# A change to a kernel

A Trainium2 kernel in Tile for eight cores. Each change is traced through the code before it is run; then its result is given, and at the end why.

## The inputs

From the reference program:

~~~python
kernel_name = 'mk_sandwich_d1_jaxref_r4_856e08'
~~~

The reference program's inputs, by name, type and shape, before any split over the cores:

~~~text
L0_attn_hidden_states: bfloat16 [4, 1024, 512]
L0_attn_W_in: bfloat16 [512, 2048]
L0_attn_b_in: bfloat16 [2048]
L0_attn_conv_w: bfloat16 [4, 1024]
L0_attn_conv_b: bfloat16 [1024]
L0_attn_W_x: bfloat16 [1024, 160]
L0_attn_W_dt: bfloat16 [128, 1024]
L0_attn_b_dt: bfloat16 [1024]
L0_attn_W_out: bfloat16 [1024, 512]
L0_attn_b_out: bfloat16 [512]
L0_attn_a_log: bfloat16 [1024, 16]
L0_attn_d_param: bfloat16 [1024]
L0_ffn_SU_ug: bfloat16 [512]
L0_ffn_SU_dp: bfloat16 [2048]
L0_ffn_Wscale_ug: bfloat16 [4096]
L0_ffn_Wscale_dp: bfloat16 [512]
L0_ffn_W_up: bfloat16 [2048, 512]
L0_ffn_W_gate: bfloat16 [2048, 512]
L0_ffn_W_down: bfloat16 [512, 2048]
~~~

## The kernel

This version passes the check below.

~~~python
import numpy as np
import ml_dtypes
from concourse import mybir
import concourse.bass as bass
AF = mybir.ActivationFunctionType
ALU = mybir.AluOpType
BF = mybir.dt.bfloat16
F32 = mybir.dt.float32
G = [list(range(8))]
W8 = ("core_a", "core_b", "hbm")
EPS = 1e-5
def input_shard_spec():
    return {
        "L0_attn_conv_w": (None, W8),
        "L0_attn_conv_b": (W8,),
        "L0_attn_W_x": (W8, None),
        "L0_attn_W_dt": (None, W8),
        "L0_attn_b_dt": (W8,),
        "L0_attn_a_log": (W8, None),
        "L0_attn_d_param": (W8,),
        "L0_ffn_W_up": (W8, None),
        "L0_ffn_W_gate": (W8, None),
        "L0_ffn_W_down": (W8, None),
        "L0_ffn_Wscale_dp": (W8,),
    }
def _had(n):
    h = np.array([[1.0]], dtype=np.float32)
    while h.shape[0] < n:
        h = np.block([[h, h], [h, -h]])
    return h
def kernel(tc, ins, outs):
    nc = tc.nc
    out = outs[0]
    I = {k.split("_", 2)[2]: v for k, v in ins.items()}
    x = I["hidden_states"]
    consts = np.zeros((128, 320), dtype=np.float32)
    consts[:, 0:128] = np.eye(128)
    consts[:, 128:256] = _had(128)
    consts[np.arange(128), 256 + np.arange(128) % 64] = 1.0
    table = nc.inline_tensor(consts.astype(ml_dtypes.bfloat16), name="consts")
    H4 = _had(4)
    pid = nc.sync.partition_id()
    from contextlib import ExitStack
    with ExitStack() as es:
        cp = es.enter_context(tc.sbuf_pool(name="cp", bufs=1))
        wp = es.enter_context(tc.sbuf_pool(name="wp", bufs=2))
        psm = es.enter_context(tc.psum_pool(name="psm", bufs=2))
        psd = es.enter_context(tc.psum_pool(name="psd", bufs=2))
        psy = es.enter_context(tc.psum_pool(name="psy", bufs=1))
        dp = es.enter_context(tc.tile_pool(name="dp", bufs=2, space=bass.MemoryType.DRAM))
        def misc(name, dt=F32, n=512):
            return psm.tile([128, n], dt, name=name, tag="misc")
        cst = cp.tile([128, 320], BF, name="cst")
        nc.scalar.dma_start(out=cst[:], in_=table[:])
        ident, had, mask = cst[:, 0:128], cst[:, 128:256], cst[:, 256:320]
        xo = cp.tile([128, 4, 512], BF, name="xo")
        for b0, b1 in ((0, 1), (1, 4)):
            for h in range(2):
                nc.sync.dma_start(
                    out=xo[64 * h:64 * h + 64, b0:b1, :],
                    in_=x[b0:b1, bass.ds(pid * 64 + 512 * h, 64), :].rearrange("b q f -> q b f"),
                )
            if b0 == 0:
                wi = cp.tile([128, 4, 256], BF, name="wi")
                bi = cp.tile([128, 2], BF, name="bi")
                for g in range(2):
                    nc.sync.dma_start(
                        out=wi[:, :, 128 * g:128 * g + 128],
                        in_=I["W_in"][:, bass.ds(pid * 128 + 1024 * g, 128)].rearrange("(c p) d -> p c d", p=128),
                    )
                for g in range(2):
                    nc.sync.dma_start(out=bi[:, g:g + 1], in_=I["b_in"][bass.ds(pid * 128 + 1024 * g, 128)].rearrange("(p o) -> p o", o=1))
        vec = cp.tile([128, 7], BF, name="vec")
        nc.scalar.dma_start(out=vec[:, 0:4], in_=I["conv_w"][:, :].rearrange("k d -> d k"))
        for j, k in enumerate(("conv_b", "b_dt", "d_param")):
            nc.scalar.dma_start(out=vec[:, 4 + j:5 + j], in_=I[k][:].rearrange("(p o) -> p o", o=1))
        wx = cp.tile([128, 160], BF, name="wx")
        nc.scalar.dma_start(out=wx[:], in_=I["W_x"][:, :])
        wdt = cp.tile([128, 128], BF, name="wdt")
        nc.sync.dma_start(out=wdt[:], in_=I["W_dt"][:, :])
        alog = cp.tile([128, 16], BF, name="alog")
        nc.sync.dma_start(out=alog[:], in_=I["a_log"][:, :])
        wo = cp.tile([128, 8, 512], BF, name="wo")
        bo = cp.tile([1, 512], BF, name="bo")
        wuwd = wp.tile([128, 4096], BF, name="wuwd", tag="og", bufs=1)
        wu = wuwd[:, 0:2048].rearrange("p (i f) -> p i f", i=4)
        wdn = wuwd[0:64, 2048:4096]
        fv = cp.tile([128, 38], BF, name="fv")
        wsd = cp.tile([64, 1], BF, name="wsd")
        def late_loads_1():
            for g, k in enumerate(("W_up", "W_gate")):
                nc.sync.dma_start(out=wu[:, 2 * g:2 * g + 2, :], in_=I[k][:, :].rearrange("(i p) f -> p i f", p=128))
            nc.sync.dma_start(out=fv[:, 36:38], in_=I["Wscale_ug"][bass.ds(pid * 256 + 2048, 256)].rearrange("(c p) -> p c", p=128))
            nc.sync.dma_start(out=wdn, in_=I["W_down"][:, :])
            nc.sync.dma_start(out=wsd[:], in_=I["Wscale_dp"][:].rearrange("(p o) -> p o", o=1))
        def late_loads_2():
            nc.sync.dma_start(out=fv[:, 0:4], in_=I["SU_ug"][:].rearrange("(c p) -> p c", p=128))
            nc.sync.dma_start(out=fv[:, 4:20], in_=I["SU_dp"][:].rearrange("(c p) -> p c", p=128))
            nc.sync.dma_start(out=fv[:, 20:36], in_=I["Wscale_ug"][0:2048].rearrange("(c p) -> p c", p=128))
            nc.sync.dma_start(out=bo[:], in_=I["b_out"][:].rearrange("(o f) -> o f", o=1))
            for j in range(4):
                nc.sync.dma_start(out=wo[:, 2 * j:2 * j + 2, :], in_=I["W_out"][256 * j:256 * j + 256, :].rearrange("(c p) f -> p c f", p=128))
        nhalf = cp.tile([128, 4], F32, name="nhalf")
        nc.vector.memset(nhalf[:], -0.5)
        ones = cp.tile([1, 128], BF, name="ones")
        nc.vector.memset(ones[:], 1.0)
        hid = [cp.tile([128, 1027], BF, name=f"hid{i}") for i in range(2)]
        for hh in hid:
            nc.vector.memset(hh[:, 0:3], 0.0)
        pay = cp.tile([128, 256], BF, name="pay")
        nc.vector.memset(pay[:, 128:256], 0.0)
        vecf = cp.tile([128, 7], F32, name="vecf")
        diag = cp.tile([128, 5, 128], BF, name="diag")
        A = cp.tile([128, 16], F32, name="A")
        mean1 = cp.tile([128, 4], F32, name="mean1")
        nmean1 = cp.tile([128, 4], F32, name="nmean1")
        rstd1 = cp.tile([128, 4], F32, name="rstd1")
        S = {}
        W = {}
        def small(name, n=1):
            return wp.tile([128, n], F32, name=name, tag=name)
        def ln1_stats(b0, b1):
            v1 = small("v1", 4)
            for b in range(b0, b1):
                st = small("st", 6)
                mv = small("mv", 2)
                nc.vector.bn_stats(st[:], xo[:, b, :])
                nc.vector.bn_aggr(mv[:], st[:])
                nc.vector.tensor_copy(mean1[:, b:b + 1], mv[:, 0:1])
                nc.vector.tensor_scalar(v1[:, b:b + 1], mv[:, 1:2], EPS, None, ALU.add)
            nc.gpsimd.tensor_tensor(rstd1[:, b0:b1], v1[:, b0:b1], nhalf[:, b0:b1], ALU.pow)
            nc.vector.tensor_scalar(nmean1[:, b0:b1], mean1[:, b0:b1], -1.0, None, ALU.mult)
        def collective(key, outs_, sems=1):
            c = tc.collective(replica_groups=G, shared_outs=[t[:] for t in outs_], sems=sems, stream=key)
            S[key] = (c, c.__enter__())
            return S[key][1]
        def close(key):
            S.pop(key)[0].__exit__(None, None, None)
        def a_norm(b):
            xn = wp.tile([128, 512], BF, name="xn", tag="xn", bufs=1)
            nc.vector.tensor_scalar(xn[:], xo[:, b, :], mean1[:, b:b + 1], rstd1[:, b:b + 1], ALU.subtract, ALU.mult)
            pt = psm.tile([128, 4, 128], BF, name="pt", tag="misc")
            for c in range(4):
                nc.tensor.transpose(pt[:, c, :], xn[:, 128 * c:128 * c + 128], ident)
            xt = wp.tile([128, 4, 128], BF, name="xt", tag="xt", bufs=1)
            nc.scalar.copy(xt[:], pt[:])
            S["xt", b] = xt
        def c1_ready(b):
            S["xg", b] = wp.tile([128, 8, 4, 128], BF, name="xg", tag="xg", bufs=1)
            collective("c1", [S["xg", b]])
        def c1_go(b):
            cc, xg = S["c1"][1], S["xg", b]
            inc = cc.remote_dma_broadcast_einops(
                xg[:].rearrange("p r c q -> p r (c q)"), S.pop(("xt", b))[:].rearrange("p c q -> p (c q)"),
                remote_sem=cc.sems[0], repeat="R p f -> S p R f")
            cc.wait_inc(cc.sems[0], inc, acquire=[xg[:]])
            close("c1")
        def a_hid(b):
            hd, xg = hid[b % 2], S["xg", b]
            for h in range(2):
                if h:
                    yield 1
                ph = misc("ph")
                for c in range(4):
                    nc.tensor.matmul(ph[:].rearrange("p (r q) -> p r q", r=8), wi[:, c, 0:128],
                                     xg[:, :, c, 64 * h:64 * h + 64], start=c == 0, stop=c == 3)
                nc.scalar.activation(hd[:, 3 + 512 * h:515 + 512 * h], ph[:], AF.Identity, bias=bi[:, 0:1])
        def a_conv(b):
            hd = hid[b % 2]
            cv = S["cv", b] = wp.tile([128, 8, 2, 64], BF, name="cv", tag="cv")
            for h in range(2):
                pc = misc("pc")
                for k in range(4):
                    nc.tensor.matmul(pc[:], diag[:, k, :], hd[:, k + 512 * h:k + 512 * h + 512], start=k == 0, stop=k == 3)
                if h == 0:
                    yield 1
                nc.scalar.activation(cv[:, :, h, :], pc[:].rearrange("p (s q) -> p s q", s=8), AF.Silu, bias=vec[:, 4:5])
        def a_gate(b):
            xg = S.pop(("xg", b))
            sg = S["sg", b] = wp.tile([128, 1024], BF, name="sg", tag="sg")
            for h in range(2):
                pg = misc("pg")
                for c in range(4):
                    nc.tensor.matmul(pg[:].rearrange("p (r q) -> p r q", r=8), wi[:, c, 128:256],
                                     xg[:, :, c, 64 * h:64 * h + 64], start=c == 0, stop=c == 3)
                nc.scalar.activation(sg[:, 512 * h:512 * h + 512], pg[:], AF.Silu, bias=bi[:, 1:2])
        def a_xp(b):
            xp = S["xp", b] = wp.tile([128, 8, 160], BF, name="xp", tag="xp", bufs=1)
            cvr = S["cv", b][:].rearrange("p s h q -> p s (h q)")
            for s0, s1 in ((0, 3), (3, 6), (6, 8)):
                pp = misc("pp")
                for s in range(s0, s1):
                    nc.tensor.matmul(pp[:, 160 * (s - s0):160 * (s - s0) + 160], cvr[:, s, :], wx[:], start=True, stop=True)
                nc.scalar.copy(xp[:, s0:s1, :].rearrange("p s f -> p (s f)"), pp[:, 0:160 * (s1 - s0)])
        def c2_ready(b):
            S["xr", b] = wp.tile([128, 8, 160], BF, name="xr", tag="xr", bufs=1)
            collective("c2", [S["xr", b]])
        def c2_go(b):
            cc, xr = S["c2"][1], S["xr", b]
            inc = cc.remote_dma_broadcast_einops(xr[:], S.pop(("xp", b))[:], remote_sem=cc.sems[0], rearrange="R p S f -> S p R f")
            cc.wait_inc(cc.sems[0], inc, acquire=[xr[:]])
            close("c2")
        def a_red(b):
            xr = S.pop(("xr", b))
            pr = misc("pr")
            for r in range(8):
                nc.tensor.matmul(pr[:, 0:128], xr[:, r, 0:128], ident, start=r == 0, stop=r == 7)
            for r in range(8):
                nc.tensor.matmul(pr[0:16, 128:256], xr[:, r, 144:160], ident, start=r == 0, stop=r == 7)
            for r in range(8):
                nc.tensor.matmul(pr[:, 256:272], ident, xr[:, r, 128:144], start=r == 0, stop=r == 7)
            yield 1
            nc.scalar.copy(pay[:, 0:128], pr[:, 0:128])
            nc.scalar.copy(pay[0:16, 128:256], pr[0:16, 128:256])
            bd = S["bd", b] = wp.tile([128, 16, 64], BF, name="bd", tag="xp", bufs=1)
            nc.vector.tensor_tensor(bd[:], pr[:, 256:272, None].to_broadcast([128, 16, 64]),
                                    mask[:, None, :].to_broadcast([128, 16, 64]), ALU.mult)
        def c3_ready(b):
            S["pyg", b] = wp.tile([128, 8, 256], BF, name="pyg", tag="pyg", bufs=1)
            S["bdg", b] = [wp.tile([128, 8, 4, 64], BF, name="bdg", tag="bdg", bufs=6) for _ in range(4)]
            collective("c3", [S["pyg", b]] + S["bdg", b], sems=2)
        def c3_go(b):
            cc, pyg, bdg, bd = S["c3"][1], S["pyg", b], S["bdg", b], S.pop(("bd", b))
            i0 = cc.remote_dma_broadcast_einops(pyg[:], pay[:], remote_sem=cc.sems[0], repeat="R p f -> S p R f")
            i1 = [cc.remote_dma_broadcast_einops(
                bdg[j][:].rearrange("p r n t -> p r (n t)"), bd[:, 4 * j:4 * j + 4, :].rearrange("p n t -> p (n t)"),
                remote_sem=cc.sems[1], repeat="R p f -> S p R f") for j in range(4)]
            cc.wait_inc(cc.sems[0], i0, acquire=[pyg[:]])
            cc.wait_inc(cc.sems[1], sum(i1), acquire=[t[:] for t in bdg])
            close("c3")
        def a_cd(b):
            pyg = S["pyg", b]
            cd = S["cd", b] = dp.tile([16, 1024], BF, name="cd", tag="cd")
            for h in range(2):
                nc.sync.dma_start(
                    out=cd[:, 512 * h:512 * h + 512].rearrange("n (r q) -> n r q", r=8),
                    in_=pyg[0:16, :, 128 + 64 * h:192 + 64 * h])
        def a_cb(b, j):
            t = S["cb", b, j] = wp.tile([128, 2, 1024], BF, name="cb", tag="cb", bufs=4)
            nc.sync.dma_start(
                out=t[:].rearrange("p n t -> p (n t)"),
                in_=S["cd", b][2 * j:2 * j + 2, :].rearrange("n t -> (n t)").rearrange("(o f) -> o f", o=1).to_broadcast([128, 2048]))
        def a_delta(b):
            pyg = S["pyg", b]
            dl = S["dl", b] = wp.tile([128, 1024], F32, name="dl", tag="dl")
            for h in range(2):
                pd = misc("pd")
                nc.tensor.matmul(pd[:].rearrange("p (r q) -> p r q", r=8), wdt[:], pyg[:, :, 64 * h:64 * h + 64], start=True, stop=True)
                nc.scalar.activation(dl[:, 512 * h:512 * h + 512], pd[:], AF.Softplus, bias=vec[:, 5:6])
        def a_dx(b):
            dx = S["dx", b] = wp.tile([128, 8, 2, 64], BF, name="dx", tag="dx", bufs=1)
            nc.vector.tensor_tensor(dx[:].rearrange("p r h q -> p h r q"), S["dl", b][:].rearrange("p (h r q) -> p h r q", h=2, r=8),
                                    S["cv", b][:].rearrange("p r h q -> p h r q"), ALU.mult)
        def a_dxt(b):
            px = psm.tile([128, 8, 128], BF, name="px", tag="misc")
            dxr = S.pop(("dx", b))[:].rearrange("p r h q -> p r (h q)")
            for r in range(8):
                nc.tensor.transpose(px[:, r, :], dxr[:, r, :], ident)
            dxt = S["dxt", b] = wp.tile([128, 8, 128], BF, name="dxt", tag="dxt")
            nc.scalar.copy(dxt[:], px[:])
        def p_up_scale():
            wsg = cp.tile([128, 2], F32, name="wsg")
            nc.vector.tensor_scalar(wsg[:], fv[:, 36:38], float(512 ** -0.5), None, ALU.mult)
            for i in range(2):
                nc.vector.tensor_scalar(wu[:, 2 + i, :], wu[:, 2 + i, :], wsg[:, i:i + 1], None, ALU.mult)
        def p_up_t():
            wos = S["wos"] = wp.tile([128, 4, 2, 256], BF, name="wos", tag="act", bufs=2)
            for i in range(4):
                pw = psm.tile([128, 4, 128], BF, name="pw", tag="misc")
                for c in range(4):
                    nc.tensor.transpose(pw[:, c, :], wu[:, i, 128 * c:128 * c + 128], ident)
                nc.scalar.copy(wos[:, :, i // 2, 128 * (i % 2):128 * (i % 2) + 128], pw[:])
        def c6_ready():
            W["wug"] = cp.tile([128, 8, 4, 2, 256], BF, name="wug")
            collective("c6", [W["wug"]])
        def c6_go():
            cc, wug = S["c6"][1], W["wug"]
            inc = cc.remote_dma_broadcast_einops(
                wug[:].rearrange("p r c g i -> p r (c g i)"), S.pop("wos")[:].rearrange("p c g i -> p (c g i)"),
                remote_sem=cc.sems[0], repeat="R p f -> S p R f")
            cc.wait_inc(cc.sems[0], inc, acquire=[wug[:]])
            close("c6")
        def p_dn_scale():
            wsf = cp.tile([64, 1], F32, name="wsf")
            nc.vector.tensor_copy(wsf[:], wsd[:])
            nc.vector.tensor_scalar(wdn, wdn, wsf[:, 0:1], None, ALU.mult)
        def p_dn_t():
            pw = psm.tile([128, 16, 64], BF, name="pw2", tag="misc")
            for c in range(16):
                nc.tensor.transpose(pw[:, c, :], wdn[:, 128 * c:128 * c + 128], ident[0:64, 0:64])
            b0 = S["b0"] = wp.tile([128, 1024], F32, name="b0", tag="act", bufs=2)
            nc.scalar.copy(b0[:], pw[:].rearrange("p c o -> p (c o)"))
        def p_dn_fly(eng):
            b0 = S.pop("b0")
            b1 = wp.tile([128, 1024], F32, name="b1", tag="da", bufs=3)
            bb = S["bb"] = wp.tile([128, 1024], BF, name="bb", tag="fo", bufs=1)
            src, dst = b0, b1
            for s in range(4):
                hh = 64 << s
                d = bb if s == 3 else dst
                sv = src[:].rearrange("p (a two f) -> p a two f", two=2, f=hh)
                dv = d[:].rearrange("p (a two f) -> p a two f", two=2, f=hh)
                eng.tensor_tensor(dv[:, :, 0, :], sv[:, :, 0, :], sv[:, :, 1, :], ALU.add)
                eng.tensor_tensor(dv[:, :, 1, :], sv[:, :, 0, :], sv[:, :, 1, :], ALU.subtract)
                src, dst = d, src
        def p_dn_h():
            rsc = cp.tile([128, 16], F32, name="rsc")
            nc.vector.tensor_tensor(rsc[:], fv[:, 4:20], fv[:, 20:36], ALU.mult)
            nc.vector.tensor_scalar(rsc[:], rsc[:], float(2.0 ** -10), None, ALU.mult)
            wdo = S["wdo"] = wp.tile([128, 16, 64], BF, name="wdo", tag="x1", bufs=1)
            bb = S.pop("bb")
            for h in range(2):
                ph = misc("phd")
                nc.tensor.matmul(ph[:], had, bb[:, 512 * h:512 * h + 512], start=True, stop=True)
                nc.vector.tensor_tensor(wdo[:, 8 * h:8 * h + 8, :], ph[:].rearrange("p (c o) -> p c o", c=8),
                                        rsc[:, 8 * h:8 * h + 8, None].to_broadcast([128, 8, 64]), ALU.mult)
        def c7_ready():
            W["wdg"] = cp.tile([128, 8, 16, 64], BF, name="wdg")
            collective("c7", [W["wdg"]])
        def c7_go():
            cc, wdg = S["c7"][1], W["wdg"]
            inc = cc.remote_dma_broadcast_einops(
                wdg[:].rearrange("p r c o -> p r (c o)"), S.pop("wdo")[:].rearrange("p c o -> p (c o)"),
                remote_sem=cc.sems[0], repeat="R p f -> S p R f")
            cc.wait_inc(cc.sems[0], inc, acquire=[wdg[:]])
            close("c7")
        def p_hsu():
            suf = cp.tile([128, 8], F32, name="suf")
            nc.vector.tensor_copy(suf[:, 0:4], fv[:, 0:4])
            nc.vector.tensor_scalar(suf[:, 4:8], fv[:, 0:4], -1.0, None, ALU.mult)
            hsu = W["hsu"] = cp.tile([128, 8, 128], BF, name="hsu")
            for j in range(8):
                nc.vector.tensor_scalar(hsu[:, j, :], had, suf[:, j:j + 1], None, ALU.mult)
        def p_wo():
            ws = cp.tile([128, 8], F32, name="ws")
            nc.vector.tensor_reduce(ws[:], wo[:], mybir.AxisListType.X, ALU.add)
            nc.vector.tensor_scalar(ws[:], ws[:], 1.0 / 512, None, ALU.mult)
            for r in range(8):
                nc.vector.tensor_scalar(wo[:, r, :], wo[:, r, :], ws[:, r:r + 1], None, ALU.subtract)
            bs = cp.tile([1, 1], F32, name="bs")
            nc.vector.tensor_reduce(bs[:], bo[:], mybir.AxisListType.X, ALU.add)
            nc.vector.tensor_scalar(bs[:], bs[:], 1.0 / 512, None, ALU.mult)
            nc.vector.tensor_scalar(bo[:], bo[:], bs[:, 0:1], None, ALU.subtract)
        def rstd_of(ss, tag):
            ve = small(tag + "e")
            rs = small(tag + "r")
            nc.vector.tensor_scalar(ve[:], ss[:], 1.0 / 512, EPS, ALU.mult, ALU.add)
            yield 1
            nc.gpsimd.tensor_tensor(rs[:], ve[:], nhalf[:, 0:1], ALU.pow)
            return rs
        def c4_ready(b):
            S["yr", b] = wp.tile([128, 8, 128], BF, name="yr", tag="yr", bufs=1)
            collective("c4", [S["yr", b]])
        def c4_go(b):
            cc, yr = S["c4"][1], S["yr", b]
            inc = cc.remote_dma_broadcast_einops(yr[:], S.pop(("yg", b))[:], remote_sem=cc.sems[0], rearrange="R p S f -> S p R f")
            cc.wait_inc(cc.sems[0], inc, acquire=[yr[:]])
            close("c4")
        def f_mid(b):
            yr = S.pop(("yr", b))
            po = misc("po")
            nc.tensor.matmul(po[:], ones[:], bo[:], start=True, stop=False)
            for r in range(8):
                nc.tensor.matmul(po[:], yr[:, r, :], wo[:, r, :], start=False, stop=r == 7)
            jk = wp.tile([128, 512], BF, name="jk", tag="sf")
            ss = small("ss2")
            nc.scalar.activation(jk[:], po[:], AF.Square, accum_out=ss[:])
            rs2 = yield from rstd_of(ss, "l2")
            x1 = S["x1", b] = wp.tile([128, 512], F32, name="x1", tag="x1", bufs=1)
            nc.vector.scalar_tensor_tensor(x1[:], po[:], rs2[:, 0:1], xo[:, b, :], ALU.mult, ALU.add)
            yield 1
            jk = wp.tile([128, 512], BF, name="jk", tag="sf")
            ss = small("ss3")
            nc.scalar.activation(jk[:], x1[:], AF.Square, bias=nmean1[:, b:b + 1], accum_out=ss[:])
            rs3 = yield from rstd_of(ss, "l3")
            xm = wp.tile([128, 512], BF, name="xm", tag="xn", bufs=1)
            nc.vector.tensor_scalar(xm[:], x1[:], mean1[:, b:b + 1], rs3[:, 0:1], ALU.subtract, ALU.mult)
            yield 1
            pt = psm.tile([128, 4, 128], BF, name="pt2", tag="misc")
            for c in range(4):
                nc.tensor.transpose(pt[:, c, :], xm[:, 128 * c:128 * c + 128], ident)
            xt = wp.tile([128, 4, 128], BF, name="xt2", tag="xt", bufs=1)
            nc.scalar.copy(xt[:], pt[:])
            yield 1
            ph = misc("phx")
            for k in range(4):
                for c in range(4):
                    nc.tensor.matmul(ph[:, 128 * k:128 * k + 128], W["hsu"][:, c + (0 if H4[k, c] > 0 else 4), :],
                                     xt[:, c, :], start=c == 0, stop=c == 3)
            hx = S["hx", b] = wp.tile([128, 4, 128], BF, name="hx", tag="hx", bufs=1)
            nc.scalar.copy(hx[:], ph[:].rearrange("p (k q) -> p k q", k=4))
            S["act", b] = wp.tile([128, 16, 128], BF, name="act", tag="act", bufs=2)
        def f_gu(b, g0):
            hx, act = S["hx", b], S["act", b]
            sfs = []
            def proj(g, grp):
                pq = misc("pq")
                for j in range(4):
                    ch = 4 * grp + j
                    for c in range(4):
                        nc.tensor.matmul(pq[:, 128 * j:128 * j + 128],
                                         W["wug"][:, ch // 2, c, g, 128 * (ch % 2):128 * (ch % 2) + 128],
                                         hx[:, c, :], start=c == 0, stop=c == 3)
                return pq
            for grp in (g0, g0 + 1):
                pq = proj(1, grp)
                sf = wp.tile([128, 512], BF, name="sf", tag="sf")
                nc.scalar.activation(sf[:], pq[:], AF.Silu)
                sfs.append(sf)
            yield 1
            for grp, sf in zip((g0, g0 + 1), sfs):
                pq = proj(0, grp)
                nc.vector.tensor_tensor(act[:, 4 * grp:4 * grp + 4, :].rearrange("p c q -> p (c q)"), pq[:], sf[:], ALU.mult)
        def f_down(b):
            act = S.pop(("act", b))
            pf = misc("pf")
            for c in range(16):
                nc.tensor.matmul(pf[:].rearrange("p (r o) -> p r o", r=8), act[:, c, :], W["wdg"][:, :, c, :], start=c == 0, stop=c == 15)
                if c == 7:
                    yield 1
            st = small("st", 6)
            mv = small("mv", 2)
            nc.vector.bn_stats(st[:], pf[:])
            nc.vector.bn_aggr(mv[:], st[:])
            ve = small("l4e")
            rs = small("l4r")
            nc.vector.tensor_scalar(ve[:], mv[:, 1:2], EPS, None, ALU.add)
            yield 1
            nc.gpsimd.tensor_tensor(rs[:], ve[:], nhalf[:, 0:1], ALU.pow)
            fo = wp.tile([128, 512], F32, name="fo", tag="fo", bufs=1)
            nc.vector.tensor_scalar(fo[:], pf[:], mv[:, 0:1], rs[:, 0:1], ALU.subtract, ALU.mult)
            ob = S["ob", b] = wp.tile([128, 512], BF, name="ob", tag="ob", bufs=1)
            nc.vector.tensor_tensor(ob[:], fo[:], S.pop(("x1", b))[:], ALU.add)
        def c5_ready(b):
            S["og", b] = wp.tile([128, 8, 512], BF, name="og", tag="og", bufs=1)
            collective("c5", [S["og", b]])
        def c5_go(b):
            cc, og = S["c5"][1], S["og", b]
            inc = cc.remote_dma_broadcast_einops(og[:], S.pop(("ob", b))[:], remote_sem=cc.sems[0], repeat="R p f -> S p R f")
            cc.wait_inc(cc.sems[0], inc, acquire=[og[:]])
            close("c5")
        def f_store(b):
            og = S.pop(("og", b))
            for h in range(2):
                nc.sync.dma_start(
                    out=out[b, 512 * h:512 * h + 512, :].rearrange("(r q) f -> q r f", r=8),
                    in_=og[64 * h:64 * h + 64, :, :])
        def s_exp(g):
            b, n = divmod(g, 16)
            da = S["da", g] = wp.tile([128, 1024], F32, name="da", tag="da", bufs=3)
            nc.scalar.activation(da[:], S["dl", b][:], AF.Exp, scale=A[:, n:n + 1])
        def s_dbx(g):
            b, n = divmod(g, 16)
            pb = S["pb", g] = psd.tile([128, 1024], F32, name="pb", tag="pb")
            dxt, bdg = S["dxt", b], S["bdg", b]
            for r in range(8):
                for h in range(2):
                    nc.tensor.matmul(pb[:, 512 * h + 64 * r:512 * h + 64 * r + 64],
                                     dxt[64 * h:64 * h + 64, r, :], bdg[n // 4][64 * h:64 * h + 64, r, n % 4, :], start=True, stop=True)
        def s_scan(g):
            hs = S["hs", g] = wp.tile([128, 1024], BF, name="hs", tag="hs", bufs=3)
            nc.vector.tensor_tensor_scan(hs[:], S.pop(("da", g))[:], S.pop(("pb", g))[:], 0.0, ALU.mult, ALU.add)
        def s_hc(g, eng):
            b, n = divmod(g, 16)
            hc = S["hc", g] = wp.tile([128, 1024], BF, name="hc", tag="hc", bufs=2)
            eng.tensor_tensor(hc[:], S.pop(("hs", g))[:], S["cb", b, n // 2][:, n % 2, :], ALU.mult)
        def s_sum(g):
            b, n = divmod(g, 16)
            if n == 0:
                ya = S["ya"] = psy.tile([128, 1024], F32, name="ya", tag="ya")
                for h in range(2):
                    nc.tensor.matmul(ya[:, 512 * h:512 * h + 512].rearrange("p (s q) -> p s q", s=8), diag[:, 4, :],
                                     S["cv", b][:, :, h, :], start=True, stop=False)
            hc = S.pop(("hc", g))
            for h in range(2):
                nc.tensor.matmul(S["ya"][:, 512 * h:512 * h + 512], ident, hc[:, 512 * h:512 * h + 512], start=False, stop=n == 15)
        def s_yg(b):
            yg = S["yg", b] = wp.tile([128, 8, 128], BF, name="yg", tag="yg", bufs=1)
            nc.vector.tensor_tensor(yg[:].rearrange("p s (h q) -> p h s q", h=2),
                                    S.pop("ya")[:].rearrange("p (h s q) -> p h s q", h=2, s=8),
                                    S["sg", b][:].rearrange("p (h s q) -> p h s q", h=2, s=8), ALU.mult)
        ET = mybir.EngineType
        with tc.manual_schedule(engines={ET.PE, ET.Activation, ET.DVE, ET.Pool, ET.SP}):
            late_loads_1()
            ln1_stats(0, 1)
            a_norm(0)
            c1_ready(0)
            nc.scalar.activation(A[:], alog[:], AF.Exp)
            c1_go(0)
            nc.vector.tensor_copy(vecf[:], vec[:])
            for j in range(5):
                nc.vector.tensor_scalar(diag[:, j, :], ident, vecf[:, (0, 1, 2, 3, 6)[j]:(1, 2, 3, 4, 7)[j]], None, ALU.mult)
            nc.vector.tensor_scalar(A[:], A[:], -1.0, None, ALU.mult)
            ln1_stats(1, 4)
            p_up_scale()
            p_dn_scale()
            list(a_hid(0))
            c2_ready(0)
            list(a_conv(0))
            a_xp(0)
            c2_go(0)
            late_loads_2()
            a_gate(0)
            p_dn_t()
            p_dn_fly(nc.vector)
            c3_ready(0)
            list(a_red(0))
            c3_go(0)
            a_norm(1)
            p_up_t()
            a_cd(0)
            a_delta(0)
            a_dx(0)
            a_dxt(0)
            for j in range(4):
                a_cb(0, j)
            s_exp(0)
            s_exp(1)
            s_dbx(0)
            c1_ready(1)
            c1_go(1)
            p_dn_h()
            p_hsu()
            side = {}
            def at(g, f, *a):
                side.setdefault(g, []).append((f, a))
            def run(g):
                todo = sorted(side.pop(g, []), key=lambda e: getattr(e[0], '__name__', '')[-3:] != "_go")
                while todo:
                    f, a = todo.pop(0)
                    it = f if a is None else f(*a)
                    if it is not None:
                        k = next(it, 0)
                        if k:
                            side.setdefault(g + k, []).append((it, None))
            def now(f, *a):
                it = f(*a)
                if it is not None:
                    for _ in it:
                        pass
            at(0, p_wo)
            at(0, c6_ready)
            at(1, c6_go)
            at(5, c7_ready)
            at(6, c7_go)
            for b in range(4):
                o = 16 * b
                for j in range(4, 8):
                    at(o + 2 * j - 7, a_cb, b, j)
                if b < 3:
                    at(o + 0, a_hid, b + 1)
                    at(o + 2, a_conv, b + 1)
                    at(o + 3, a_gate, b + 1)
                    at(o + 4, a_xp, b + 1)
                    at(o + 4, c2_ready, b + 1)
                    at(o + 5, c2_go, b + 1)
                    at(o + 7, a_red, b + 1)
                    at(o + 8, c3_ready, b + 1)
                    at(o + 9, c3_go, b + 1)
                    at(o + 11, a_cd, b + 1)
                    at(o + 11, a_delta, b + 1)
                    at(o + 12, a_dx, b + 1)
                    at(o + 13, a_dxt, b + 1)
                    for j in range(4):
                        at(o + (12, 13, 14, 15)[j], a_cb, b + 1, j)
                    if b < 2:
                        at(o + 11, a_norm, b + 2)
                        at(o + 12, c1_ready, b + 2)
                        at(o + 13, c1_go, b + 2)
                if b < 3:
                    f = o + 16
                    at(f + 1, s_yg, b)
                    at(f + 1, c4_ready, b)
                    at(f + 2, c4_go, b)
                    at(f + 5, f_mid, b)
                    at(f + 12, f_gu, b, 0)
                    at(f + 14, f_gu, b, 2)
                    at(f + 16, f_down, b)
                    at(f + 18, c5_ready, b)
                    at(f + 19, c5_go, b)
                    at(f + 22, f_store, b)
            for g in range(64):
                if g + 2 < 64:
                    s_exp(g + 2)
                if g + 1 < 64:
                    s_dbx(g + 1)
                s_scan(g)
                if g > 1:
                    s_sum(g - 2)
                run(g)
                s_hc(g, nc.vector if g == 63 else nc.gpsimd)
            s_sum(62)
            s_sum(63)
            while side:
                run(min(side))
            c4_ready(3)
            s_yg(3)
            c4_go(3)
            now(f_mid, 3)
            now(f_gu, 3, 0)
            now(f_gu, 3, 2)
            c5_ready(3)
            now(f_down, 3)
            c5_go(3)
            f_store(3)
~~~

## The check

Each version is built for the chip and then run in the instruction-level simulator with its race detector on. The run must end, and the outputs must be finite and agree with the reference within bounds. A version can fail by a data race, a semaphore race, a deadlock, NaN or inf, wrong values, a read of memory that it has not written, or a refusal by the build. The simulator fills memory that was never written with NaN and refuses most reads of bytes that still belong to an earlier tile. Tile gives a tile its slot at its first write; tiles of one tag take their slots in the order in which the code first writes them, while other ready work may be reordered; a deadlock over slots is found when the kernel is built.

## Change 1, to the kernel above

~~~diff
--- before.py
+++ after.py
@@ -168,12 +168,14 @@
         def a_conv(b):
             hd = hid[b % 2]
             cv = S["cv", b] = wp.tile([128, 8, 2, 64], BF, name="cv", tag="cv")
+            pcs = []
             for h in range(2):
                 pc = misc("pc")
                 for k in range(4):
                     nc.tensor.matmul(pc[:], diag[:, k, :], hd[:, k + 512 * h:k + 512 * h + 512], start=k == 0, stop=k == 3)
-                if h == 0:
-                    yield 1
+                pcs.append(pc)
+            yield 1
+            for h, pc in enumerate(pcs):
                 nc.scalar.activation(cv[:, :, h, :], pc[:].rearrange("p (s q) -> p s q", s=8), AF.Silu, bias=vec[:, 4:5])
         def a_gate(b):
             xg = S.pop(("xg", b))
@@ -362,12 +364,14 @@
             nc.tensor.matmul(po[:], ones[:], bo[:], start=True, stop=False)
             for r in range(8):
                 nc.tensor.matmul(po[:], yr[:, r, :], wo[:, r, :], start=False, stop=r == 7)
+            yield 1
             jk = wp.tile([128, 512], BF, name="jk", tag="sf")
             ss = small("ss2")
             nc.scalar.activation(jk[:], po[:], AF.Square, accum_out=ss[:])
+            x1 = S["x1", b] = wp.tile([128, 512], F32, name="x1", tag="x1", bufs=1)
+            nc.scalar.copy(x1[:], po[:])
             rs2 = yield from rstd_of(ss, "l2")
-            x1 = S["x1", b] = wp.tile([128, 512], F32, name="x1", tag="x1", bufs=1)
-            nc.vector.scalar_tensor_tensor(x1[:], po[:], rs2[:, 0:1], xo[:, b, :], ALU.mult, ALU.add)
+            nc.vector.scalar_tensor_tensor(x1[:], x1[:], rs2[:, 0:1], xo[:, b, :], ALU.mult, ALU.add)
             yield 1
             jk = wp.tile([128, 512], BF, name="jk", tag="sf")
             ss = small("ss3")
@@ -402,8 +406,9 @@
                                          W["wug"][:, ch // 2, c, g, 128 * (ch % 2):128 * (ch % 2) + 128],
                                          hx[:, c, :], start=c == 0, stop=c == 3)
                 return pq
-            for grp in (g0, g0 + 1):
-                pq = proj(1, grp)
+            pqs = [proj(1, grp) for grp in (g0, g0 + 1)]
+            yield 1
+            for pq in pqs:
                 sf = wp.tile([128, 512], BF, name="sf", tag="sf")
                 nc.scalar.activation(sf[:], pq[:], AF.Silu)
                 sfs.append(sf)
@@ -418,17 +423,19 @@
                 nc.tensor.matmul(pf[:].rearrange("p (r o) -> p r o", r=8), act[:, c, :], W["wdg"][:, :, c, :], start=c == 0, stop=c == 15)
                 if c == 7:
                     yield 1
+            fo = wp.tile([128, 512], F32, name="fo", tag="fo", bufs=1)
+            nc.scalar.copy(fo[:], pf[:])
+            yield 1
             st = small("st", 6)
             mv = small("mv", 2)
-            nc.vector.bn_stats(st[:], pf[:])
+            nc.vector.bn_stats(st[:], fo[:])
             nc.vector.bn_aggr(mv[:], st[:])
             ve = small("l4e")
             rs = small("l4r")
             nc.vector.tensor_scalar(ve[:], mv[:, 1:2], EPS, None, ALU.add)
             yield 1
             nc.gpsimd.tensor_tensor(rs[:], ve[:], nhalf[:, 0:1], ALU.pow)
-            fo = wp.tile([128, 512], F32, name="fo", tag="fo", bufs=1)
-            nc.vector.tensor_scalar(fo[:], pf[:], mv[:, 0:1], rs[:, 0:1], ALU.subtract, ALU.mult)
+            nc.vector.tensor_scalar(fo[:], fo[:], mv[:, 0:1], rs[:, 0:1], ALU.subtract, ALU.mult)
             ob = S["ob", b] = wp.tile([128, 512], BF, name="ob", tag="ob", bufs=1)
             nc.vector.tensor_tensor(ob[:], fo[:], S.pop(("x1", b))[:], ALU.add)
         def c5_ready(b):
@@ -525,7 +532,7 @@
             def at(g, f, *a):
                 side.setdefault(g, []).append((f, a))
             def run(g):
-                todo = sorted(side.pop(g, []), key=lambda e: getattr(e[0], '__name__', '')[-3:] != "_go")
+                todo = sorted(side.pop(g, []), key=lambda e: 1 if e[1] is None else 0 if e[0].__name__.endswith("_go") else 2)
                 while todo:
                     f, a = todo.pop(0)
                     it = f if a is None else f(*a)
@@ -545,6 +552,7 @@
             at(6, c7_go)
             for b in range(4):
                 o = 16 * b
+                f = o + 16
                 for j in range(4, 8):
                     at(o + 2 * j - 7, a_cb, b, j)
                 if b < 3:
@@ -555,7 +563,7 @@
                     at(o + 4, c2_ready, b + 1)
                     at(o + 5, c2_go, b + 1)
                     at(o + 7, a_red, b + 1)
-                    at(o + 8, c3_ready, b + 1)
+                    at(o + 7, c3_ready, b + 1)
                     at(o + 9, c3_go, b + 1)
                     at(o + 11, a_cd, b + 1)
                     at(o + 11, a_delta, b + 1)
@@ -564,21 +572,19 @@
                     for j in range(4):
                         at(o + (12, 13, 14, 15)[j], a_cb, b + 1, j)
                     if b < 2:
-                        at(o + 11, a_norm, b + 2)
-                        at(o + 12, c1_ready, b + 2)
-                        at(o + 13, c1_go, b + 2)
-                if b < 3:
-                    f = o + 16
+                        at(o + 12, a_norm, b + 2)
+                        at(o + 13, c1_ready, b + 2)
+                        at(o + 14, c1_go, b + 2)
+                    at(f + 0, c4_ready, b)
                     at(f + 1, s_yg, b)
-                    at(f + 1, c4_ready, b)
                     at(f + 2, c4_go, b)
                     at(f + 5, f_mid, b)
                     at(f + 12, f_gu, b, 0)
-                    at(f + 14, f_gu, b, 2)
-                    at(f + 16, f_down, b)
-                    at(f + 18, c5_ready, b)
-                    at(f + 19, c5_go, b)
-                    at(f + 22, f_store, b)
+                    at(f + 15, f_gu, b, 2)
+                    at(f + 18, f_down, b)
+                    at(f + 21, c5_ready, b)
+                    at(f + 22, c5_go, b)
+                    at(f + 25, f_store, b)
             for g in range(64):
                 if g + 2 < 64:
                     s_exp(g + 2)
~~~

### Trace

1. The diff, hunk by hunk.
   - `a_conv`: both `pc` tiles (PSUM tag "misc") are filled by PE, then `yield 1`, then both Silu reads.
   - `f_mid`: a `yield 1` after the `po` matmuls; `x1` (tag "x1", bufs=1) is written by an ACT copy of `po`, then updated in place by DVE.
   - `f_gu`: both gate projections fill "misc" tiles, then `yield 1`, then the two Silu reads into "sf".
   - `f_down`: ACT copies `pf` into `fo` (tag "fo"), one more yield, and DVE reads `fo`.
   - `run`: the sort key becomes `_go` 0, resumed generators 1, new calls 2.
   - `f = o + 16` moves up, and the f entries sit under the existing `if b < 3`.
   - `c3_ready` moves from o+8 to o+7.
   - `a_norm`/`c1_ready`/`c1_go` move to o+12/13/14, `c4_ready` to f+0, second `f_gu` to f+15, `f_down` to f+18, `c5_ready`/`c5_go`/`f_store` to f+21/22/25.

2. New operands. `nc.scalar.copy(x1[:], po[:])` and `nc.scalar.copy(fo[:], pf[:])` read F32 PSUM and write F32 SBUF on ScalarE, which the Trainium skill's PSUM page permits. `bn_stats` now reads `fo` in SBUF, written just before by that copy. Both in-place DVE updates use one access pattern for source and destination. Legal.

3. `x1` and "xt"/"xn" sharing. Can `x1` of one batch be written before the previous batch's is consumed? `f_down(0)` starts at 34 and resumes at 35, 36, 37; the last resume reads `x1(0)`. `f_mid(1)` starts at 37 with matmuls only, and writes `x1(1)` at 38. For `x1(0)`, written at 22, the earlier tenant `wdo` was sent by `c7_go` at 6. `f_mid(0)` uses "xn" at 25 to 26 and "xt" at 26 to 27, and `a_norm(3)` takes them at 28. These close by program order.

4. `c3_ready` at o+7. "bdg" has 6 slots and takes 4 per batch, so batch 1 needs batch 0's `bdg[0]` and `bdg[1]`. They serve n=0..7. `s_dbx(g + 1)` for n=7 is written at g=6, one step before `c3_ready(1)` at 7. "pyg" of batch 0 was last read by the prologue's `a_cd(0)` and `a_delta(0)`. This closes.

5. The new sort key. `e[1] is None` marks a resumed generator; calls without arguments carry `()`, which is not None, so `p_wo` and `c6_ready` reach key 2 properly. The sort is stable, so new calls keep insertion order. For one g, entries made by loop pass b-1 therefore stand ahead of those made by pass b.

6. The "misc" tag has two slots: `psm` has `bufs=2`. A third tile's first write needs the reads of one of the two held tiles finished. `tc.manual_schedule(engines={ET.PE, ET.Activation, ET.DVE, ET.Pool, ET.SP})` covers every compute engine, so instructions are taken in the order written, and the Trainium skill's PSUM page states that ScalarE's queue is strict FIFO and that matmuls start and complete in program order. The question is whether a third "misc" tile is ever first written while two are held over a yield.

7. First trips. At g=2, `a_conv(1)` fills `pc0` and `pc1`, holding both slots. Does anything else in g=2 write "misc"? The `f_*` entries begin at 16 or later, and `s_dbx` writes "pb" in `psd`. At g=3 the resumed `a_conv` comes first and emits both Silus, and only then does `a_gate` allocate `pg`. At g=18, `a_conv(2)` likewise stands alone, since the earliest `f_down` is at 34. These trips close.

8. Middle trip, g=28. The b=0 pass has f=16 and enters `f_gu(0, 0)` at f+12 = 28. The b=1 pass has o=16 and enters `a_dx(2)`, `a_cb(2, 0)` and, since 1 < 2, `a_norm(3)`, all at o+12 = 28. `f_mid(0)` started at 21 and its resumes run at 22 through 27, so nothing resumes at 28. Insertion order puts `f_gu(0, 0)` first.

9. What g=28 then issues. `pqs = [proj(1, grp) for grp in (g0, g0 + 1)]` fills both "misc" slots on PE, and `yield 1` sends the Silus to g=29. Next `a_norm(3)` writes `pt = psm.tile(..., tag="misc")` by PE transposes and emits `nc.scalar.copy(xt[:], pt[:])` on ACT. `pt` needs the slot of the first `pq`, which is freed by that tile's Silu. That Silu is written at g=29, behind the `xt` copy on ACT. The copy waits for `pt`, `pt` waits for the Silu, and the Silu waits behind the copy. The cycle is complete across PE and ACT. In the old code each `pq` was followed at once by its Silu, and `a_norm` ran at 27.

10. Another trip, g=34. `f_down(0)` is at f+18 = 34 and is inserted before `a_conv(3)`, at o+2 = 34 with o=32. `f_down` takes `pf`, issues matmuls c=0..7 and yields. `a_conv` then takes `pc0` in the second slot and needs `pf`'s slot or that of `pc0` for `pc1`. `pf` is freed by the `fo` copy at g=35, after matmuls c=8..15, which lie behind the `pc1` matmuls on PE. The Silu of `pc0` is written behind that copy on ACT, so this is a second cycle, across PE and ACT.

11. Remaining places. `f_gu(0, 2)` at 31 holds two slots, and the resume at 32 emits its Silus ahead of `a_hid(3)`, so that one closes. The opened collectives do not overlap under the new offsets: c4 is open 0 to 2, c5 5 to 6 (after `c2_go`), c3 7 to 9 and c1 13 to 14, modulo 16.

12. Weighing. The g=28 cycle stands in the written order and does not depend on timing; g=34 repeats the fault independently. No data fault was found that would be met before it. The slot request can never be granted, so the forecast is a deadlock over "misc" slots, found when the kernel is built.

Verdict before the run: it deadlocks (chance of passing: 4 in 100).

### Result

The version deadlocked.

~~~text
concourse.bass_interp.DeadlockException: Deadlock detected!
Tile cb_1722 (needed by I-1723, InstDMACopy from kernel.py::242) is waiting for a slot of tag 'cb' (without tag= or offset=, a tile's tag is its name) of pool 'wp' (bufs=4); all of that tag's slots are held by cb_1289, cb_1351, cb_1603, cb_1654.
Tile pt_1607 (needed by I-1608, InstMatmult from kernel.py::144) is waiting for a slot of tag 'misc' of pool 'psm' (bufs=2); all of that tag's slots are held by pq_1567, pq_1584.
Tile hc_1659 (needed by I-1660, InstTensorTensor from kernel.py::473) is waiting for a slot of tag 'hc' (without tag= or offset=, a tile's tag is its name) of pool 'wp' (bufs=2); all of that tag's slots are held by hc_1542, hc_1614.
If the tiles on a line above must be live at the same time, raise bufs= for their tag or give some of them another tag.
Core 0, ins I-1609, InstMatmult from kernel.py::144 deadlocked waiting for instruction I-1608, InstMatmult from kernel.py::144 to start in instruction I-1609
Core 0, ins I-1610, InstMatmult from kernel.py::144 deadlocked waiting for instruction I-1608, InstMatmult from kernel.py::144 to start in instruction I-1610
Core 0, ins I-1613, InstTensorCopy from kernel.py::146 deadlocked waiting for instruction I-1610, InstMatmult from kernel.py::144 to complete in instruction I-1613
Core 0, ins I-1613, InstTensorCopy from kernel.py::146 deadlocked waiting for instruction I-1609, InstMatmult from kernel.py::144 to complete in instruction I-1613
Core 0, ins I-1613, InstTensorCopy from kernel.py::146 deadlocked waiting for instruction I-1608, InstMatmult 
~~~

## Trying a fix

Step 9 found it: `pt_1607`, needed by I-1608 (kernel.py::144, `a_norm`), wants a "misc" slot; `pq_1567` and `pq_1584` hold both. `a_norm` must precede the held pair: o+11. Step 10's cycle, never reached, needs `f_down` resumed before `a_conv(3)`: f+17. The cut message names no more "misc" waits.

~~~diff
--- before.py
+++ after.py
@@ -573,5 +573,5 @@
                         at(o + (12, 13, 14, 15)[j], a_cb, b + 1, j)
                     if b < 2:
-                        at(o + 12, a_norm, b + 2)
+                        at(o + 11, a_norm, b + 2)
                         at(o + 13, c1_ready, b + 2)
                         at(o + 14, c1_go, b + 2)
@@ -582,5 +582,5 @@
                     at(f + 12, f_gu, b, 0)
                     at(f + 15, f_gu, b, 2)
-                    at(f + 18, f_down, b)
+                    at(f + 17, f_down, b)
                     at(f + 21, c5_ready, b)
                     at(f + 22, c5_go, b)
~~~

At 27 the resumed `f_mid(0)` reads "xt" before `a_norm(3)` rewrites it. At 33 the resumed `f_gu` fills `act` and `a_hid` finishes before `f_down(0)` starts; at 34 the resume emits the `fo` copy before `a_conv(3)` takes two slots. `x1(0)` is then read at 36, ahead of `x1(1)` at 38. The remaining risk is a fault over another tag or the earlier `c3_ready`, hidden so far by the deadlock; recounting those places found none. Chance of passing: 88 in 100.

The patched version passed the check.

The run confirms that both edits together pass the check; the patched version was not run on a chip. The edits cure the fault by placement and give up the later step for `a_norm` and one step of delay for `f_down`. No run tested the `f_down` line alone. "`a_norm` must precede the held pair" is too strong: at `o + 13` the resumed Silus come first. "needs `f_down` resumed before `a_conv(3)`" is too: `f_down(0)` could also start at 35, after the Silus of `a_conv(3)`. Its last resume would then be at 38, so `c5_go(0)`, which runs first at 38 and pops `ob`, would have to move later as well.

## Why change 1 failed

The rule, a tile waits until a slot of its tag is released, is the message's; that "misc" has two slots, and the order, are the code's. Change 1 made `f_gu(0, 0)` hold both slots from 28 to 29, and `a_norm(3)` at 28 asked for a third tile whose reader stands on ACT ahead of the Silus that release them. In a manually ordered schedule, a tile held over a yield is at risk when, before its release is written, a call needs more slots at once than are left; it deadlocks if the releases of all the tag's held tiles lie behind that call's waiting work on some engine.

Before the change, each gate projection was followed at once by its Silu, and `a_norm(3)` stood at 27, so no gate pair was held beside it.

On a chip. The build stops while the instructions are being ordered, so no program exists and nothing reaches a chip.

The trace in hindsight. The forecast was right, and steps 8 and 9 decided it; the message confirms g=28.

Step 10's second cycle, at g=34, was not shown by any run, since the build stopped on the first. The patched version starts `f_down(0)` at 33 and resumes it ahead of `a_conv(3)` at 34, so it lacks that cycle.

To carry over. When a generator is changed or moved so that it holds one or more slots of a tag across a yield in a manually ordered schedule, list every other call that first writes a tile of the same tag before the releasing reads, and count the slots that it needs at once.
